# Division of PSUM evacuation between ScalarE and VectorE in the cross-attention batch loop, with the PE waits that rely on it

A Trainium2 kernel in raw Bass, reviewed for correctness before it was run.

## The reference

~~~python
import numpy as np
import jax
import jax.numpy as jnp
def _softmax(x, axis=-1):
    return jax.nn.softmax(x, axis=axis)
def _gelu(x):
    return jax.nn.gelu(x, approximate=True)
def _silu(x):
    return jax.nn.silu(x)
def _sigmoid(x):
    return jax.nn.sigmoid(x)
def _layernorm(x, axis=-1, eps=1e-05):
    m = jnp.mean(x, axis=axis, keepdims=True)
    v = jnp.var(x, axis=axis, keepdims=True)
    return (x - m) / jnp.sqrt(v + eps)
def _scatter_add(tgt, idx, src, axis=0):
    return tgt.at[idx].add(src)
def _segment_sum(src, seg, n):
    return jax.ops.segment_sum(src, seg, n)
kernel_name = 'mk_perceiver_d1_seqx_r2_f82b91'
def setup_inputs(seed: int=0):
    np.random.seed(seed)
    _w = jnp.asarray
    def _rec_inputs():
        import jax
        import jax.numpy as jnp
        _rk = jax.random.key(seed)
        x = 7.22e-05 + 1 * jax.random.normal(jax.random.fold_in(_rk, 1), (16, 64, 512), jnp.float32)
        _lenS = 64 - jax.random.randint(jax.random.fold_in(_rk, 7), (16,), 0, max(1, 64 // 4) + 1, jnp.int32)
        _lenS2 = 1601 - jax.random.randint(jax.random.fold_in(_rk, 8), (16,), 0, max(1, 1601 // 4) + 1, jnp.int32)
        _ctx_1024P = jax.random.normal(jax.random.fold_in(_rk, 11), (16, 16, 512), jnp.float32)
        _ctx_1024c = jax.random.dirichlet(jax.random.fold_in(_rk, 511), 0.3 * jnp.ones((16,), jnp.float32), (16, 1601))
        _ctx_1024t = jnp.einsum('bsk,bkd->bsd', _ctx_1024c, _ctx_1024P)
        _ctx_1024t = _ctx_1024t * jax.lax.rsqrt(jnp.mean(jnp.square(_ctx_1024t)) + 1e-12) * 0.953939
        ctx_1024 = 4.13588e-05 + 0.999923 * (_ctx_1024t + 0.3 * jax.random.normal(jax.random.fold_in(_rk, 611), (16, 1601, 512), jnp.float32))
        _validS = jnp.arange(64)[None, :] < _lenS[:, None]
        _validS2 = jnp.arange(1601)[None, :] < _lenS2[:, None]
        _causal = jnp.tril(jnp.ones((64, 64), dtype=bool))
        mask_1x1xSxS2_if1 = jnp.where(jnp.ones((1, 1, 64, 1601), dtype=bool), 1, 0).astype(jnp.int32)
        return (x, ctx_1024, mask_1x1xSxS2_if1)
    x, ctx_1024, mask_1x1xSxS2_if1 = _rec_inputs()
    def _L0_xattn_setup():
        import jax, jax.numpy as jnp
        import numpy as np
        D_MODEL = 512
        HEADS = 16
        D_K = D_MODEL // HEADS
        key = jax.random.key(seed)
        ks = jax.random.split(key, 12)
        B, S = (4, 1024)
        s = 1.0 / np.sqrt(D_MODEL)
        return {'q': jax.random.normal(ks[0], (B, S, D_MODEL), jnp.float32), 'k': jax.random.normal(ks[1], (B, S, D_MODEL), jnp.float32), 'v': jax.random.normal(ks[2], (B, S, D_MODEL), jnp.float32), 'mask': jnp.ones((1, 1, S, S), jnp.int32), 'w_q': jax.random.normal(ks[3], (D_MODEL, D_MODEL), jnp.float32) * s, 'b_q': jnp.zeros((D_MODEL,), jnp.float32), 'w_k': jax.random.normal(ks[4], (D_MODEL, D_MODEL), jnp.float32) * s, 'b_k': jnp.zeros((D_MODEL,), jnp.float32), 'w_v': jax.random.normal(ks[5], (D_MODEL, D_MODEL), jnp.float32) * s, 'b_v': jnp.zeros((D_MODEL,), jnp.float32), 'w_o': jax.random.normal(ks[6], (D_MODEL, D_MODEL), jnp.float32) * s, 'b_o': jnp.zeros((D_MODEL,), jnp.float32)}
    _L0_xattn_all = _L0_xattn_setup()
    _L0_xattn_in = {k: v for k, v in _L0_xattn_all.items() if k in ('w_q', 'b_q', 'w_k', 'b_k', 'w_v', 'b_v', 'w_o', 'b_o')}
    del _L0_xattn_all
    def _L0_attn_setup():
        import jax, jax.numpy as jnp
        import numpy as np
        MODEL_DIM = 512
        NUM_HEADS = 16
        D_K = MODEL_DIM // NUM_HEADS
        MAX_SEQ_LEN = 2048
        def _xavier(key, shape):
            fan_in, fan_out = (shape[1], shape[0])
            limit = np.sqrt(6.0 / (fan_in + fan_out)).astype(np.float32)
            return jax.random.uniform(key, shape, jnp.float32, -limit, limit)
        key = jax.random.key(seed)
        ks = jax.random.split(key, 6)
        x = jax.random.normal(ks[0], (2, 1024, MODEL_DIM), jnp.float32)
        wq = _xavier(ks[1], (MODEL_DIM, MODEL_DIM))
        wk = _xavier(ks[2], (MODEL_DIM, MODEL_DIM))
        wv = _xavier(ks[3], (MODEL_DIM, MODEL_DIM))
        wo = _xavier(ks[4], (MODEL_DIM, MODEL_DIM))
        bq = jnp.zeros((MODEL_DIM,), jnp.float32)
        bk = jnp.zeros((MODEL_DIM,), jnp.float32)
        bv = jnp.zeros((MODEL_DIM,), jnp.float32)
        bo = jnp.zeros((MODEL_DIM,), jnp.float32)
        half = D_K // 2
        theta = jnp.power(10000.0, jnp.arange(half, dtype=jnp.float32) * (-2.0 / D_K))
        angles = jnp.arange(MAX_SEQ_LEN, dtype=jnp.float32)[:, None] * theta[None, :]
        rot_cos = jnp.cos(angles)
        rot_sin = jnp.sin(angles)
        return {'x': x, 'wq': wq, 'bq': bq, 'wk': wk, 'bk': bk, 'wv': wv, 'bv': bv, 'wo': wo, 'bo': bo, 'rot_cos': rot_cos, 'rot_sin': rot_sin}
    _L0_attn_all = _L0_attn_setup()
    _L0_attn_in = {k: v for k, v in _L0_attn_all.items() if k in ('wq', 'bq', 'wk', 'bk', 'wv', 'bv', 'wo', 'bo', 'rot_cos', 'rot_sin')}
    del _L0_attn_all
    def _L0_ffn_setup():
        import jax, jax.numpy as jnp
        import numpy as np
        HIDDEN = 512
        INNER = 2048
        def _weight_quant(w):
            scale = 1.0 / jnp.clip(jnp.mean(jnp.abs(w)), 1e-05)
            wq = jnp.clip(jnp.round(w * scale), -1.0, 1.0) / scale
            return w + jax.lax.stop_gradient(wq - w)
        def _act_quant(x):
            scale = 127.0 / jnp.clip(jnp.max(jnp.abs(x), axis=-1, keepdims=True), 1e-05)
            xq = jnp.clip(jnp.round(x * scale), -128.0, 127.0) / scale
            return x + jax.lax.stop_gradient(xq - x)
        def _bitlinear(x, w):
            return jnp.einsum('bsi,oi->bso', _act_quant(x), _weight_quant(w))
        key = jax.random.key(seed)
        k0, k1, k2, k3 = jax.random.split(key, 4)
        x = jax.random.normal(k0, (4, 1024, HIDDEN), dtype=jnp.float32)
        w_gate = jax.random.normal(k1, (INNER, HIDDEN), dtype=jnp.float32) / np.sqrt(HIDDEN)
        w_up = jax.random.normal(k2, (INNER, HIDDEN), dtype=jnp.float32) / np.sqrt(HIDDEN)
        w_down = jax.random.normal(k3, (HIDDEN, INNER), dtype=jnp.float32) / np.sqrt(INNER)
        return {'x': x, 'w_gate': w_gate, 'w_up': w_up, 'w_down': w_down}
    _L0_ffn_all = _L0_ffn_setup()
    _L0_ffn_in = {k: v for k, v in _L0_ffn_all.items() if k in ('w_gate', 'w_up', 'w_down')}
    del _L0_ffn_all
    return {'x': x, 'ctx_1024': ctx_1024, 'mask_1x1xSxS2_if1': mask_1x1xSxS2_if1, 'L0_xattn_w_q': _L0_xattn_in['w_q'], 'L0_xattn_b_q': _L0_xattn_in['b_q'], 'L0_xattn_w_k': _L0_xattn_in['w_k'], 'L0_xattn_b_k': _L0_xattn_in['b_k'], 'L0_xattn_w_v': _L0_xattn_in['w_v'], 'L0_xattn_b_v': _L0_xattn_in['b_v'], 'L0_xattn_w_o': _L0_xattn_in['w_o'], 'L0_xattn_b_o': _L0_xattn_in['b_o'], 'L0_attn_wq': _L0_attn_in['wq'], 'L0_attn_bq': _L0_attn_in['bq'], 'L0_attn_wk': _L0_attn_in['wk'], 'L0_attn_bk': _L0_attn_in['bk'], 'L0_attn_wv': _L0_attn_in['wv'], 'L0_attn_bv': _L0_attn_in['bv'], 'L0_attn_wo': _L0_attn_in['wo'], 'L0_attn_bo': _L0_attn_in['bo'], 'L0_attn_rot_cos': _L0_attn_in['rot_cos'], 'L0_attn_rot_sin': _L0_attn_in['rot_sin'], 'L0_ffn_w_gate': _L0_ffn_in['w_gate'], 'L0_ffn_w_up': _L0_ffn_in['w_up'], 'L0_ffn_w_down': _L0_ffn_in['w_down']}
def reference(x, ctx_1024, mask_1x1xSxS2_if1, L0_xattn_w_q, L0_xattn_b_q, L0_xattn_w_k, L0_xattn_b_k, L0_xattn_w_v, L0_xattn_b_v, L0_xattn_w_o, L0_xattn_b_o, L0_attn_wq, L0_attn_bq, L0_attn_wk, L0_attn_bk, L0_attn_wv, L0_attn_bv, L0_attn_wo, L0_attn_bo, L0_attn_rot_cos, L0_attn_rot_sin, L0_ffn_w_gate, L0_ffn_w_up, L0_ffn_w_down):
    import jax
    import jax.numpy as jnp
    def _L0_xattn_ref(q, k, v, mask, w_q, b_q, w_k, b_k, w_v, b_v, w_o, b_o):
        import jax, jax.numpy as jnp
        import numpy as np
        D_MODEL = 512
        HEADS = 16
        D_K = D_MODEL // HEADS
        B, S, _ = q.shape
        def split_heads(x):
            return x.reshape(B, -1, HEADS, D_K).transpose(0, 2, 1, 3)
        query = split_heads(q @ w_q.T + b_q)
        key = split_heads(k @ w_k.T + b_k)
        value = split_heads(v @ w_v.T + b_v)
        scores = jnp.einsum('bhqd,bhkd->bhqk', query, key) / np.sqrt(D_K)
        scores = jnp.where(mask == 0, jnp.float32(-1000000000.0), scores)
        attn = jax.nn.softmax(scores, axis=-1)
        x = jnp.einsum('bhqk,bhkd->bhqd', attn, value)
        x = x.transpose(0, 2, 1, 3).reshape(B, S, D_MODEL)
        return x @ w_o.T + b_o
    def _L0_attn_ref(x, wq, bq, wk, bk, wv, bv, wo, bo, rot_cos, rot_sin):
        import jax, jax.numpy as jnp
        import numpy as np
        MODEL_DIM = 512
        NUM_HEADS = 16
        D_K = MODEL_DIM // NUM_HEADS
        MAX_SEQ_LEN = 2048
        def _xavier(key, shape):
            fan_in, fan_out = (shape[1], shape[0])
            limit = np.sqrt(6.0 / (fan_in + fan_out)).astype(np.float32)
            return jax.random.uniform(key, shape, jnp.float32, -limit, limit)
        b, t, m = x.shape
        h, d = (NUM_HEADS, m // NUM_HEADS)
        q = (x @ wq.T + bq).reshape(b, h, t, d)
        k = (x @ wk.T + bk).reshape(b, h, t, d)
        v = (x @ wv.T + bv).reshape(b, h, t, d)
        c = rot_cos[t]
        s = rot_sin[t]
        def rope(u):
            ur = u.reshape(b, h, t, d // 2, 2)
            re, im = (ur[..., 0], ur[..., 1])
            return jnp.stack([re * c - im * s, re * s + im * c], axis=-1).reshape(b, h, t, d)
        q, k = (rope(q), rope(k))
        scores = jnp.einsum('bhqd,bhkd->bhqk', q, k) / np.float32(np.sqrt(d))
        p = jax.nn.softmax(scores, axis=-1)
        o = jnp.einsum('bhqk,bhkd->bhqd', p, v)
        o = o.transpose(0, 2, 1, 3).reshape(b, t, m)
        return o @ wo.T + bo
    def _L0_ffn_ref(x, w_gate, w_up, w_down):
        import jax, jax.numpy as jnp
        import numpy as np
        HIDDEN = 512
        INNER = 2048
        def _weight_quant(w):
            scale = 1.0 / jnp.clip(jnp.mean(jnp.abs(w)), 1e-05)
            wq = jnp.clip(jnp.round(w * scale), -1.0, 1.0) / scale
            return w + jax.lax.stop_gradient(wq - w)
        def _act_quant(x):
            scale = 127.0 / jnp.clip(jnp.max(jnp.abs(x), axis=-1, keepdims=True), 1e-05)
            xq = jnp.clip(jnp.round(x * scale), -128.0, 127.0) / scale
            return x + jax.lax.stop_gradient(xq - x)
        def _bitlinear(x, w):
            return jnp.einsum('bsi,oi->bso', _act_quant(x), _weight_quant(w))
        gate = jax.nn.silu(_bitlinear(x, w_gate))
        up = _bitlinear(x, w_up)
        return _bitlinear(gate * up, w_down)
    x = x + _L0_xattn_ref(_layernorm(x, axis=-1), ctx_1024, ctx_1024, mask_1x1xSxS2_if1, L0_xattn_w_q, L0_xattn_b_q, L0_xattn_w_k, L0_xattn_b_k, L0_xattn_w_v, L0_xattn_b_v, L0_xattn_w_o, L0_xattn_b_o)
    x = x + _L0_attn_ref(_layernorm(x, axis=-1), L0_attn_wq, L0_attn_bq, L0_attn_wk, L0_attn_bk, L0_attn_wv, L0_attn_bv, L0_attn_wo, L0_attn_bo, L0_attn_rot_cos, L0_attn_rot_sin)
    x = x + _L0_ffn_ref(_layernorm(x, axis=-1), L0_ffn_w_gate, L0_ffn_w_up, L0_ffn_w_down)
    return x
_drawn_inputs = setup_inputs
def setup_inputs(seed=0):
    import zlib
    import numpy as np
    out = dict(_drawn_inputs(seed))
    spreads = {'L0_xattn_b_q': (0.0, 0.382),
     'L0_xattn_b_k': (0.0, 0.8),
     'L0_xattn_b_v': (0.0, 0.1),
     'L0_xattn_b_o': (0.0, 0.1),
     'L0_attn_bq': (0.0, 0.445),
     'L0_attn_bk': (0.0, 0.313),
     'L0_attn_bv': (0.0, 0.291),
     'L0_attn_bo': (0.0, 0.1)}
    factors = {}
    for name, (base, spread) in spreads.items():
        noise = np.random.default_rng([zlib.crc32(name.encode()), seed]).standard_normal(out[name].shape)
        drawn = base * np.exp(spread * noise) if base else spread * noise
        out[name] = jnp.asarray(drawn.astype(out[name].dtype))
    for name, factor in factors.items():
        out[name] = (out[name] * factor).astype(out[name].dtype)
    return out
~~~

## The kernel before

This version passed the check below.

Parts that the change does not touch are left out, as marked.

~~~python
from contextlib import ExitStack
import numpy as np
import concourse.bass as bass
import concourse.mybir as mybir
P = 128
B, S, D = 16, 64, 512
H, DK = 16, 32
S2 = 1601
FF = 2048
NC = D // DK
FFN_W = FF * D // 128
KC = D // P
ROWS = B * S
RT = ROWS // P
G = D // P
PAIRS = H // 2
CH = -(-S2 // P)
S2P = S2 + S2 % 2
SB = 4
SW = -(-S2P // (2 * SB)) * 2
S2W = SB * SW
TILE_CHUNKS = [3, 3, 3, 4]
TILES = len(TILE_CHUNKS)
TILE_OFF = [P * sum(TILE_CHUNKS[:j]) for j in range(TILES)]
TILE_COLS = [min(S2P, TILE_OFF[j] + P * TILE_CHUNKS[j]) - TILE_OFF[j] for j in range(TILES)]
TILE_MAX = max(TILE_COLS)
TILE_C0 = [sum(TILE_CHUNKS[:j]) for j in range(TILES)]
LATE_V = range(TILE_C0[-1], CH)
EARLY_K = range(0, 2)
BANK = 512
BIG = 3.0e38
MASKED = 1.0e9
PADDED = 4.0e9
EPS = 1e-5
QSCALE = float(DK) ** -0.5
MAGIC = 1.5 * 2.0 ** 23
# ... lines 37 to 40 left out
ALU = mybir.AluOpType
ACT = mybir.ActivationFunctionType
AX = mybir.AxisListType
def chunk_rows(c):
    return min(P, S2 - P * c)
class Ring:
    def __init__(self, banks, engines):
        self.banks, self.engines = banks, engines
# ... lines 49 to 69 left out
def build(nc, x, ctx, mask, xw_q, xb_q, xw_k, xb_k, xw_v, xb_v, xw_o, xb_o,
          aw_q, ab_q, aw_k, ab_k, aw_v, ab_v, aw_o, ab_o, rot_c, rot_s,
          w_gate, w_up, w_down, out):
    with ExitStack() as whole:
        def sem(name):
            return whole.enter_context(nc.semaphore(name))
        PS = whole.enter_context(nc.psum_tensor("PS", [P, 8, BANK], F32))
        base = -(-nc.sbuf_base // 32) * 32
        size = (nc.sbuf_usable_end - base) // 32 * 32
        whole.enter_context(nc.sbuf_tensor("slab", [P, size], mybir.dt.uint8))
        base = -(-base // 32) * 32
        class Area:
            def __init__(self, start, end=size):
                self.at, self.end = start, end
            def put(self, name, shape, dt=F32):
                n = int(np.prod(shape[1:])) * (2 if dt == BF16 else 4)
                t = nc.alloc_sbuf_tensor_at(name, shape, dt, offset=base + self.at)
                self.at += -(-n // 32) * 32
                assert self.at <= self.end, (name, self.at, self.end)
                return t
        fixed = Area(0)
        ident = fixed.put("ident", [P, P])
        featT = fixed.put("featT", [P, KC, ROWS])
        x_res_at = fixed.at
        x_res = fixed.put("x_res", [P, RT, D])
        key_weights = Area(x_res_at, fixed.at)
        wk_hi, wk_lo = (key_weights.put(n, [P, KC, D], F32R) for n in ("wk_hi", "wk_lo"))
        one = Area(fixed.at)
        wv_hi, wv_lo = one.put("wv_hi", [P, KC, D], F32R), one.put("wv_lo", [P, KC, D], F32R)
        c_at = one.at
        c_raw = [one.put(f"c_raw{i}", [P, KC, TILE_MAX]) for i in range(2)]
        c_hi = [one.put(f"c_hi{i}", [P, KC, TILE_MAX], F32R) for i in range(2)]
        low = Area(c_at)
        c_lo = [low.put(f"c_lo{i}", [P, KC, TILE_MAX], F32R) for i in range(2)]
        after_tiles = one.at
        kT_hi, kT_lo = one.put("kT_hi", [P, G, S2W], F32R), one.put("kT_lo", [P, G, S2W], F32R)
        v_at = one.at
        v_sb = one.put("v_sb", [P, CH, D])
        nmask = one.put("nmask", [P, S2W])
        any_key = one.put("any_key", [P, 1])
        row_on = one.put("row_on", [P, S])
        qblk_hi, qblk_lo = one.put("qblk_hi", [P, PAIRS, P], F32R), one.put("qblk_lo", [P, PAIRS, P], F32R)
        tick = one.put("tick", [P, 1])
        nmax, rsum, rinv = (one.put(n, [P, 2]) for n in ("nmax", "rsum", "rinv"))
        bk_col, bv_col, bq_col, bq_neg = (one.put(n, [P, G]) for n in ("bk_col", "bv_col", "bq_col", "bq_neg"))
        prob_at = one.at
        prob = [one.put(f"prob{i}", [P, S2W]) for i in range(2)]
        probT = [one.put(f"probT{i}", [P, CH, P]) for i in range(4)]
        pre = Area(prob_at)
        x_n = pre.put("x_n", [P, RT, D])
        w_raw = [pre.put(f"w_raw{i}", [P, KC, D]) for i in range(2)]
        stat, mv = pre.put("stat", [P, RT, 6]), pre.put("mv", [P, RT, 2])
        rt_ = [pre.put(f"rt{i}", [P, RT]) for i in range(5)]
        any_rep = pre.put("any_rep", [P, P])
        x_nT = Area(v_at).put("x_nT", [P, KC, ROWS])
        two = Area(fixed.at, after_tiles)
        aw = {n: two.put("aw_" + n, [P, KC, D]) for n in ("xo", "v", "q", "k")}
        bias_at = two.at
        bias_rep = {n: two.put("bias_" + n, [P, D]) for n in ("xo", "v", "o")}
        bq_c, bk_c, bq_s = (two.put(n, [P, NC]) for n in ("bq_c", "bk_c", "bq_s"))
        rc, rs, qgain = (two.put(n, [P, 1]) for n in ("rc", "rs", "qgain"))
        rsq = two.put("rsq", [P, 2])
        st2, mv2 = two.put("st2", [P, RT, 6]), two.put("mv2", [P, RT, 2])
        r2 = [two.put(f"r2_{i}", [P, RT]) for i in range(5)]
        m2, l2 = two.put("m2", [P, 2, 8]), two.put("l2", [P, 2, 8])
        rl2 = two.put("rl2", [P, 2, H, 4])
        wsum, wtot, wmean, wscale = (two.put(n, [P, 3]) for n in ("wsum", "wtot", "wmean", "wscale"))
        am, qs, dq = (two.put(n, [P, RT]) for n in ("am", "qs", "dq"))
        dq_gate, dq_up = two.put("dq_gate", [P, RT]), two.put("dq_up", [P, RT])
        am2, qs2, dq2 = (two.put(n, [P, RT]) for n in ("am2", "qs2", "dq2"))
        quarter = two.put("quarter", [P, 4])
        ident_b = two.put("ident_b", [P, P], BF16)
        vst_at = two.at
        vst = [two.put(f"vst{i}", [P, D]) for i in range(2)]
        late = Area(after_tiles)
        aw_out_at = late.at
        aw_out = late.put("aw_out", [P, KC, D])
        v2_at = late.at
        v2 = late.put("v2", [P, 2, 4, H, DK])
        kd = [late.put(f"kd{i}", [P, 2, 2, 4, S]) for i in range(2)]
        h_sb = late.put("h_sb", [P, RT, D])
        q2_at = late.at
        q2 = late.put("q2", [P, ROWS // 4, NC])
        k2 = late.put("k2", [P, ROWS // 4, NC])
        raw_a_at = late.at
        raw_a = late.put("raw_a", [P, FFN_W])
        tern_gate = late.put("tern_gate", [P, FFN_W], BF16)
        p2 = [Area(bias_at + i * 4 * D).put(f"p2_{i}", [P, 8, S]) for i in range(2)]
        pT2 = [Area(vst_at + i * 4 * D).put(f"pT2_{i}", [P, 4, P]) for i in range(2)]
        raw_up = Area(fixed.at, bias_at).put("raw_up", [P, FFN_W])
        terns = Area(q2_at, raw_a_at)
        tern_up, tern_down = terns.put("tern_up", [P, FFN_W], BF16), terns.put("tern_down", [P, FFN_W], BF16)
        hqT = Area(aw_out_at, v2_at).put("hqT", [P, KC, ROWS], BF16)
        small = Area(v2_at)
        q_tmp = [small.put(f"q_tmp{i}", [P, D]) for i in range(2)]
        hq = [small.put(f"hq{i}", [P, D], BF16) for i in range(2)]
        ffn = Area(raw_a_at, raw_a_at + 4 * FFN_W)
        gated = [ffn.put(f"gated{i}", [P, FF]) for i in range(2)]
        gq = [ffn.put(f"gq{i}", [P, FF], BF16) for i in range(2)]
        gqT = [ffn.put(f"gqT{i}", [P, FF // P, P], BF16) for i in range(2)]
        w_loaded = [sem(f"w_loaded{i}") for i in range(2)]
        x_loaded = sem("x_loaded")
        small_loaded = sem("small_loaded")
        mask_loaded = sem("mask_loaded")
        ident_zero = sem("ident_zero")
        consts_ready = sem("consts_ready")
        w_hi_ready, w_lo_ready = sem("w_hi_ready"), sem("w_lo_ready")
        ln_step = sem("ln_step")
        ln_sqrt = sem("ln_sqrt")
        x_normed = sem("x_normed")
        bias_ready = sem("bias_ready")
        mask_step = sem("mask_step")
        q_ready = sem("q_ready")
        c_loaded = [sem(f"c_loaded{i}") for i in range(2)]
        hi_ready, lo_ready = sem("hi_ready"), sem("lo_ready")
        tile_done = sem("tile_done")
        filled = sem("filled")
        emptied_act, emptied_dve = sem("emptied_act"), sem("emptied_dve")
        key_hi_ready = sem("key_hi_ready")
        qblk_zero = sem("qblk_zero")
        pads_ready = sem("pads_ready")
        ones_ready = sem("ones_ready")
        spread_step = sem("spread_step")
        qblk_ready = sem("qblk_ready")
        qk_done = sem("qk_done")
        capped = sem("capped")
        pv_done = sem("pv_done")
        o_taken = sem("o_taken")
        exp_done = sem("exp_done")
        rinv_ready = sem("rinv_ready")
        prob_ready = sem("prob_ready")
        emptied = {"act": emptied_act, "dve": emptied_dve}
        SB0 = 0
        OB = 7
        PRE_FILLS = [("x", t) for t in range(RT)] + [("q", g, h) for g in range(G) for h in range(2)] \
            + [("k", 0, g) for g in range(G)]
        pre_ring = Ring([4, 5, 6], ["dve" if f[0] == "k" else "act" if n % 2 == 0 else "dve"
                                    for n, f in enumerate(PRE_FILLS)])
        body_fills = {last: batch_fills(last) for last in (False, True)}
        NF = len(body_fills[False])
        ring = Ring([4, 5, 6], ["dve" if f[0] == "k" else "act" if n % 2 == 0 else "dve"
                                for n, f in enumerate(body_fills[False])])
        NE = {e: ring.engines.count(e) for e in ("act", "dve")}
        PRE_E = {e: pre_ring.engines.count(e) for e in ("act", "dve")}
        PRE_F = len(PRE_FILLS)
        PRE_K, NK = G, TILES * G
        def wait_bank_free(pe, b, n):
            if n >= 3:
                prev, back = n - 3, 0
            else:
                prev, back = max(m for m in range(NF) if m % 3 == n), 1
            e = ring.engines[prev]
            pe.wait_ge(emptied[e], b * NE[e] + (PRE_E[e] + ring.emptied(prev) - back * NE[e]))
        def wait_fill_emptied(eng, b, n):
            e = ring.engines[n]
            eng.wait_ge(emptied[e], b * NE[e] + (PRE_E[e] + ring.emptied(n)))
        def wait_filled(eng, b, n):
            eng.wait_ge(filled, b * NF + (PRE_F + n + 1))
        def by_bank(t):
            return t[:, :].rearrange("p (n c) -> p n c", n=SB)
        def scores_of(p):
            return PS[:, SB0:SB0 + SB, 0:SW]
        def split_products(pe, psum, pairs):
            n = len(pairs)
            for i, (lh, ll, rh, rl) in enumerate(pairs):
                pe.matmul(psum, lh, rh, start=(i == 0), stop=False)
                pe.matmul(psum, lh, rl, start=False, stop=False)
                last = pe.matmul(psum, ll, rh, start=False, stop=(i == n - 1))
            return last
        def key_fill(pe, bank, j, g):
            cols = TILE_COLS[j]
            gs = slice(g * P, (g + 1) * P)
            return split_products(pe, PS[:, bank, 0:cols], [
                (wk_hi[:, k, gs], wk_lo[:, k, gs], c_hi[j % 2][:, k, 0:cols], c_lo[j % 2][:, k, 0:cols])
                for k in range(KC)])
        def value_fill(pe, bank, j, c):
            m = chunk_rows(c)
            cs = slice((c - TILE_C0[j]) * P, (c - TILE_C0[j]) * P + m)
            return split_products(pe, PS[0:m, bank, :], [
                (c_hi[j % 2][:, k, cs], c_lo[j % 2][:, k, cs], wv_hi[:, k, :], wv_lo[:, k, :])
                for k in range(KC)])
        def pe_batch(pe, b, last):
            fills = body_fills[last]
            at = {f: n for n, f in enumerate(fills)}
            def scores(p):
                if p == 0:
                    pe.wait_ge(qblk_ready, b + 1)
                    wait_fill_emptied(pe, b, at[("k", TILES - 1, G - 1)])
                pe.wait_ge(capped, b * PAIRS + (p + 1))
                for q in range(SB):
                    keys_of = slice(q * SW, (q + 1) * SW)
                    mm = split_products(pe, PS[:, SB0 + q, 0:SW], [
                        (qblk_hi[:, p, :], qblk_lo[:, p, :], kT_hi[:, p // 2, keys_of], kT_lo[:, p // 2, keys_of])])
                mm.then_inc(qk_done, 1)
            def turn(p):
                pe.wait_ge(prob_ready, b * PAIRS + (p + 1))
                for q in range(4):
                    n = at[("t", p, q)]
                    wait_bank_free(pe, b, n)
                    for c in range(4 * q, min(4 * q + 4, CH)):
                        m = chunk_rows(c)
                        mm = pe.transpose(PS[0:m, ring.bank(n), (c % 4) * P:(c % 4) * P + P],
                                          prob[p % 2][:, c * P:c * P + m], ident[:, :])
                    mm.then_inc(filled, 1)
            def weigh(g, half):
                if half == 0:
                    for q in range(4):
                        wait_fill_emptied(pe, b, at[("t", 2 * g + 1, q)])
                    pe.wait_ge(o_taken, b * G + (g + 1))
                for c in (range(0, 7), range(7, CH))[half]:
                    m = chunk_rows(c)
                    for i in range(2):
                        p = 2 * g + i
                        mm = pe.matmul(PS[64 * i:64 * i + 64, OB, 0:P],
                                       v_sb[0:m, c, 64 * p:64 * p + 64], probT[p % 4][0:m, c, :],
                                       start=(c == 0), stop=(c == CH - 1))
                if half == 1:
                    mm.then_inc(pv_done, 1)
            def keys(j, groups):
                for g in groups:
                    n = at[("k", j, g)]
                    wait_bank_free(pe, b, n)
                    key_fill(pe, ring.bank(n), j, g).then_inc(filled, 1)
            def values(j, chunks):
                for c in chunks:
                    n = at[("v", j, c)]
                    wait_bank_free(pe, b, n)
                    value_fill(pe, ring.bank(n), j, c).then_inc(filled, 1)
            for j in range(TILES):
                if j:
                    pe.wait_ge(hi_ready, b * 2 * TILES + 2 * (j + 1))
                    pe.wait_ge(lo_ready, b * 2 * TILES + 2 * (j + 1))
                    keys(j, range(G))
                if j < TILES - 1:
                    values(j, range(TILE_C0[j], TILE_C0[j] + TILE_CHUNKS[j]))
            values(TILES - 1, LATE_V[0:1])
            scores(0)
            values(TILES - 1, LATE_V[1:2])
            for p in range(1, PAIRS):
                scores(p)
                values(TILES - 1, LATE_V[p + 1:p + 2])
                if p >= 3 and p % 2 == 0:
                    weigh((p - 3) // 2, 1)
                turn(p - 1)
                if p >= 3 and p % 2 == 1:
                    weigh((p - 3) // 2, 0)
            weigh(G - 2, 1)
            if not last:
                pe.wait_ge(hi_ready, b * 2 * TILES + 2 * (TILES + 1))
                pe.wait_ge(lo_ready, b * 2 * TILES + 2 * (TILES + 1))
                keys(0, EARLY_K)
            turn(PAIRS - 1)
            if not last:
                keys(0, range(EARLY_K[-1] + 1, G))
            weigh(G - 1, 0)
            weigh(G - 1, 1)
        def empty_key(eng_name, eng, src, j, g):
            cols = slice(TILE_OFF[j], TILE_OFF[j] + TILE_COLS[j])
            hi, lo = kT_hi[:, g, cols], kT_lo[:, g, cols]
            src = src[:, 0:TILE_COLS[j]]
            if eng_name == "act":
                return eng.activation(hi, src, ACT.Identity, bias=bk_col[:, g:g + 1])
            return eng.scalar_tensor_tensor(out=lo, in0=src, scalar=bk_col[:, g:g + 1], in1=hi.bitcast(F32),
                                            op0=ALU.add, op1=ALU.subtract)
        def copy(eng_name, eng, dst, src):
            if eng_name == "act":
                return eng.activation(dst, src, ACT.Copy)
            return eng.tensor_copy(dst, src)
        def fills_before_key(n):
            return sum(f[0] == "k" for f in body_fills[False][:n])
        def empty_fill(eng_name, eng, b, n, fill):
            kind, j, i = fill
            wait_filled(eng, b, n)
            if kind == "k":
                if j == 0:
                    eng.wait_ge(qk_done, b * PAIRS + PAIRS)
                key = PRE_K + 1 + fills_before_key(n)
                if eng_name == "act":
                    empty_key(eng_name, eng, PS[:, ring.bank(n), :], j, i).then_inc(key_hi_ready, 1)
                    return
                eng.wait_ge(key_hi_ready, b * NK + key)
                ins = empty_key(eng_name, eng, PS[:, ring.bank(n), :], j, i)
            elif kind == "v":
                if j == 0:
                    eng.wait_ge(pv_done, b * G + 1)
                m = chunk_rows(i)
                ins = copy(eng_name, eng, v_sb[0:m, i, :], PS[0:m, ring.bank(n), :])
            else:
                if j >= 4:
                    eng.wait_ge(pv_done, b * G + j // 2)
                else:
                    eng.wait_ge(pv_done, b * G + 1)
                if i < 3:
                    dst = probT[j % 4][:, 4 * i:4 * i + 4, :].rearrange("p c n -> p (c n)")
                    src = PS[:, ring.bank(n), :]
                else:
                    m = chunk_rows(CH - 1)
                    dst, src = probT[j % 4][0:m, CH - 1, :], PS[0:m, ring.bank(n), 0:P]
                ins = copy(eng_name, eng, dst, src)
            ins.then_inc(emptied[eng_name], 1)
        def side_batch(eng_name, eng, b, last):
            fills = body_fills[last]
            at = {f: n for n, f in enumerate(fills)}
            value_fills = [("v", TILES - 1, c) for c in LATE_V]
            def empty(which):
                for n, f in enumerate(fills):
                    if (ring.engines[n] == eng_name or f[0] == "k") and which(f):
                        empty_fill(eng_name, eng, b, n, f)
            def split(j, half=None):
                if half is None:
                    split(j, 0)
                    split(j, 1)
                    return
                ks = slice(half * KC // 2, (half + 1) * KC // 2)
                jj, nb = j % TILES, j // TILES
                cols = TILE_COLS[jj]
                hi = c_hi[jj % 2][:, ks, 0:cols]
                eng.wait_ge(tile_done_fill(b, j - 2)[0], tile_done_fill(b, j - 2)[1])
                if eng_name == "act":
                    eng.wait_ge(c_loaded[jj % 2], b * (16 * TILES // 2) + 16 * (nb * TILES // 2 + jj // 2 + 1))
                    eng.activation(hi, c_raw[jj % 2][:, ks, 0:cols], ACT.Copy).then_inc(hi_ready, 1)
                else:
                    eng.wait_ge(hi_ready, b * 2 * TILES + (2 * j + half + 1))
                    eng.tensor_tensor(c_lo[jj % 2][:, ks, 0:cols], c_raw[jj % 2][:, ks, 0:cols],
                                      hi.bitcast(F32), ALU.subtract).then_inc(lo_ready, 1)
            def tile_done_fill(b, j):
                n = at[("v", j, TILE_C0[j] + TILE_CHUNKS[j] - 1)]
                return filled, b * NF + (PRE_F + n + 1)
            def soften(p):
                if eng_name == "dve":
                    eng.wait_ge(qk_done, b * PAIRS + (p + 1))
                    if p >= 2:
                        wait_filled(eng, b, at[("t", p - 2, 3)])
                    eng.memset(tick[:, :], 0.0)
                    eng.tensor_tensor_reduce(by_bank(prob[p % 2]), scores_of(p), by_bank(nmask), 1.0, BIG,
                                             ALU.add, ALU.min, nmax[:, p % 2:p % 2 + 1]).then_inc(capped, 1)
                else:
                    eng.wait_ge(capped, b * PAIRS + (p + 2))
                    eng.activation(prob[p % 2][:, :], prob[p % 2][:, :], ACT.Exp, scale=-1.0,
# ... lines 409 to 417 left out
            def take_output(g):
                if eng_name == "act":
# ... lines 420 to 425 left out
                    ins.then_inc(o_taken, 1)
            empty(lambda f: f[0] == "v" and f[1] == 0)
            for j in range(1, TILES - 1):
                empty(lambda f, j=j: f[0] == "k" and f[1] == j)
                empty(lambda f, j=j: f == ("v", j, TILE_C0[j]))
                split(j + 1)
                empty(lambda f, j=j: f[0] == "v" and f[1] == j and f[2] > TILE_C0[j])
            empty(lambda f: f[0] == "k" and f[1] == TILES - 1)
            empty(lambda f: f in value_fills[0:1])
            soften(0)
            empty(lambda f: f in value_fills[1:2])
            normalise(0)
            for p in range(1, PAIRS):
                soften(p)
                empty(lambda f, p=p: f in value_fills[p + 1:p + 2])
                empty(lambda f, p=p: f[0] == "t" and f[1] == p - 1)
                normalise(p)
                if p in (3, 5) and not last:
                    split(TILES, (p - 3) // 2)
                if p >= 4 and p % 2 == 0:
                    take_output((p - 4) // 2)
            take_output(G - 2)
            if not last:
                empty(lambda f: f[0] == "k" and f[1] == 0 and f[2] in EARLY_K)
            empty(lambda f: f[0] == "t" and f[1] == PAIRS - 1)
            if not last:
                empty(lambda f: f[0] == "k" and f[1] == 0 and f[2] not in EARLY_K)
                split(TILES + 1)
                if eng_name == "dve":
# ... lines 455 to 473 left out
        def load_tile(sp, b, j):
            cols = TILE_COLS[j]
            src = ctx[b, :, :, TILE_OFF[j]:TILE_OFF[j] + cols] if isinstance(b, int) else \
                ctx[bass.ds(b, 1), :, :, TILE_OFF[j]:TILE_OFF[j] + cols].rearrange("o p k c -> p (o k) c")
            sp.dma_start(c_raw[j % 2][:, :, 0:cols], src).then_inc(c_loaded[j % 2], 16)
        def empty_pre(name, eng, n, f):
# ... lines 480 to 484 left out
            elif f[0] == "q":
                _, g, h = f
                dst = featT[:, g, h * BANK:(h + 1) * BANK]
                if name == "act":
                    eng.wait_ge(bias_ready, 1)
                    ins = eng.activation(dst, src, ACT.Identity, scale=-QSCALE, bias=bq_neg[:, g:g + 1])
                else:
                    ins = eng.tensor_scalar(dst, src, bq_col[:, g:g + 1], -QSCALE, ALU.add, ALU.mult)
            else:
                if name == "act":
                    eng.wait_ge(small_loaded, 48)
# ... lines 496 to 549 left out
        SMALL_LOADS = [(bias_rep["xo"], xb_o), (bias_rep["v"], ab_v), (bias_rep["o"], ab_o), (bq_c, ab_q),
                       (bk_c, ab_k), (rc, rot_c), (rs, rot_s)]
        SMALLS = len(SMALL_LOADS)
        v_scratch = nc.dram_tensor("v_scratch", [ROWS, D], F32).ap()
        SUM_STEPS, TOTAL_STEPS, SCALE_STEPS = [0, 5, 10], [1, 6, 11], [1, 6, 11]
        WEIGHT_STEPS, CLAMP_STEPS = [2, 7, 12], [2, 7, 12]
        FILLS2 = [("y", t, "dve") for t in range(RT)] + [("h", t, "act") for t in range(RT)] \
            + [("v", t, "dve") for t in range(RT)] + [("q", t, "act") for t in range(NC // 2)] \
            + [("k", t, "dve") for t in range(NC // 2)]
        ring2 = Ring([0, 1, 2, 3], [f[2] for f in FILLS2])
        FILLS3 = [("o", t, "act") for t in range(RT)] + [("z", t, "dve") for t in range(RT)] \
            + [("x", t, "act") for t in range(RT)]
        for t in range(RT + 1):
            if t < RT:
                FILLS3 += [(w, (t, n), e) for n in range(FF // BANK) for w, e in (("gate", "act"), ("up", "dve"))]
            if t >= 1:
                FILLS3 += [("g", (t - 1, n), "act") for n in range(2)] + [("down", t - 1, "dve")]
        ring3 = Ring([4, 5, 6, 7], [f[2] for f in FILLS3])
        at2 = {f[:2]: n for n, f in enumerate(FILLS2)}
        at3 = {f[:2]: n for n, f in enumerate(FILLS3)}
        V_READ = (B - 1) * NF + PRE_F + 1 + body_fills[True].index(("v", TILES - 1, CH - 1))
        K_READ = (B - 1) * NF + PRE_F + 1 + body_fills[True].index(("k", TILES - 1, G - 1))
        STEPS = 2 * PAIRS
        def pe_tail(pe):
# ... lines 574 to 581 left out
            pe.wait_ge(o_taken, B * G + 1)
            for n, (kind, t, _) in enumerate(FILLS2):
                ring_wait(ring2, emptied2, n)
                bank = PS[:, ring2.bank(n), :]
# ... lines 586 to 594 left out
                elif kind == "v":
# ... lines 596 to 598 left out
                    mm = chunks4(bank, lambda k: featT[:, k, rows], lambda k: aw["v"][:, k, :])
                else:
                    if t == 0:
                        pe.wait_ge(aw_loaded[kind], 16)
# ... lines 603 to 613 left out
            for st in range(STEPS + 2):
# ... lines 615 to 636 left out
                if st >= 2:
# ... lines 638 to 640 left out
                    if t == 0:
                        pe.wait_ge(v2_loaded, 64)
                    if t % 4 == 0 and t:
                        pe.wait_ge(o2_taken, t // 4)
                    for hh in range(2):
# ... lines 646 to 652 left out
                    mm.then_inc(pv2_done, 1)
            for n, (kind, t, _) in enumerate(FILLS3):
                ring_wait(ring3, emptied3, n)
                if n == 0:
# ... lines 657 to 676 left out
                elif kind in ("gate", "up"):
                    t, i = t
                    w = tern_gate if kind == "gate" else tern_up
                    if (t, i) == (0, 0):
                        pe.wait_ge(tern_ready, 1 if kind == "gate" else 2)
                        pe.wait_ge(emptied3["act"], ring3.emptied(at3[("x", RT - 1)]))
                    mm = chunks4(bank, lambda k: hqT[:, k, t * P:(t + 1) * P],
                                 lambda k: w[:, k * FF + i * BANK:k * FF + (i + 1) * BANK])
                elif kind == "g":
                    t, i = t
                    pe.wait_ge(gquantised, t + 1)
                    for c in range(8):
                        mm = pe.transpose(bank.bitcast(BF16)[:, c * P:(c + 1) * P],
                                          gq[t % 2][:, (8 * i + c) * P:(8 * i + c + 1) * P], ident_b[:, :])
                else:
                    if t == 0:
                        pe.wait_ge(tern_ready, 3)
# ... lines 694 to 698 left out
        def act_tail(act):
            act.wait_ge(ln2_step, RT + 2)
            act.activation(r2[1][:, :], r2[0][:, :], ACT.Sqrt).then_inc(ln2_sqrt, 1)
            for n, (kind, t, e) in enumerate(FILLS2):
                if e != "act":
                    continue
                src = PS[:, ring2.bank(n), :]
                if kind == "q" and t == 0:
                    act.wait_ge(gain_step, 4)
                act.wait_ge(filled2, n + 1)
                if kind == "h":
                    ins = act.activation(featT[:, :, t * P:(t + 1) * P], src.rearrange("p (k c) -> p k c", k=KC), ACT.Copy)
                else:
                    for half in range(2):
                        c = 2 * t + half
# ... lines 714 to 722 left out
            for st in range(STEPS + 1):
# ... lines 724 to 735 left out
                if st in WEIGHT_STEPS:
                    i = WEIGHT_STEPS.index(st)
                    scale_weights(i, raw_up if i == 1 else raw_a)
            for n, (kind, t, e) in enumerate(FILLS3):
                if kind == "x" and t == 0:
                    act.wait_ge(ln3_step, RT + 2)
                    act.activation(r2[1][:, :], r2[0][:, :], ACT.Sqrt).then_inc(ln3_sqrt, 1)
# ... lines 743 to 751 left out
                elif kind == "gate":
# ... lines 753 to 755 left out
                    ins = act.activation(gated[t % 2][:, i * BANK:(i + 1) * BANK], src, ACT.Silu,
                                         scale=dq_gate[:, t:t + 1])
                else:
                    t, i = t
                    ins = act.activation(gqT[t % 2][:, 8 * i:8 * i + 8, :].rearrange("p c r -> p (c r)"),
# ... lines 761 to 788 left out
        def dve_tail(dve):
            for n, (kind, t, e) in enumerate(FILLS2):
                if kind == "h" and t == 0:
                    dve.tensor_reduce(quarter[:, :], ident[:, :].rearrange("p (j c) -> p j c", j=4), AX.X,
                                      ALU.add).then_inc(quarter_ready, 1)
# ... lines 794 to 811 left out
                elif kind == "v":
# ... lines 813 to 815 left out
                    ins = dve.tensor_tensor(vst[t % 2][:, :], src, bias_rep["v"][:, :], ALU.add)
                else:
                    dve.wait_ge(filled2, n + 1)
                    for half in range(2):
# ... lines 820 to 854 left out
            for st in range(STEPS + 1):
# ... lines 856 to 865 left out
                if st >= 1:
# ... lines 867 to 871 left out
                    dve.reciprocal(rl2[:, u, 2 * hp:2 * hp + 2, :].rearrange("p h j -> p (h j)"),
                                   l2[:, t % 2, :]).then_inc(rl2_ready, 1)
                if st >= 6 and (st - 6) % 4 == 0:
                    take_outputs((st - 6) // 4)
                if st in SUM_STEPS:
                    i = SUM_STEPS.index(st)
                    weigh_up(i, raw_up if i == 1 else raw_a)
                if st in SCALE_STEPS:
                    weight_scale(SCALE_STEPS.index(st))
                if st in CLAMP_STEPS:
                    i = CLAMP_STEPS.index(st)
                    clamp_weights(i, raw_up if i == 1 else raw_a)
                    if i == 0:
                        ternary(0, raw_a, tern_gate)
# ... lines 886 to 888 left out
            ternary(2, raw_a, tern_down)
            for n, (kind, t, e) in enumerate(FILLS3):
                src = PS[:, ring3.bank(n), :]
                if kind == "x" and t == 0:
                    layernorm_stats(dve, x_res, emptied3["dve"], RT, st2, mv2, r2, ln3_step, ln3_sqrt, 1, 0)
                    for i in range(RT):
# ... lines 895 to 923 left out
                elif kind == "up":
# ... lines 925 to 930 left out
                    if i == FF // BANK - 1:
# ... lines 932 to 948 left out
                        dve.tensor_scalar(gq[t % 2][:, :], row, -MAGIC, 127.0, ALU.add,
                                          ALU.min).then_inc(gquantised, 1)
                else:
                    dve.wait_ge(filled3, n + 1)
                    dve.scalar_tensor_tensor(out=x_res[:, t, :], in0=src, scalar=dq2[:, t:t + 1],
# ... lines 954 to 988 left out
        def _(sp):
# ... lines 990 to 1002 left out
            def batch(b, last):
                fills = body_fills[last]
                for j in range(2, TILES if last else TILES + 2):
                    end = fills.index(("v", j - 2, TILE_C0[j - 2] + TILE_CHUNKS[j - 2] - 1))
                    sp.wait_ge(filled, b * NF + (PRE_F + end + 1))
                    load_tile(sp, b + j // TILES, j % TILES)
            with sp.Fori(0, B - 1) as b:
                batch(b, False)
            batch(B - 1, True)
            sync_tail(sp)
# ... lines 1013 to 1026 left out
        def _(act):
# ... lines 1028 to 1039 left out
            first_tile(1)
            for n, f in enumerate(PRE_FILLS):
                if pre_ring.engines[n] == "act" or f[0] == "k":
                    empty_pre("act", act, n, f)
            act.wait_ge(pv_done, 1)
            act.activation(row_on[:, :], PS[:, OB, 0:S], ACT.Copy).then_inc(o_taken, 1)
            with act.Fori(0, B - 1) as b:
                side_batch("act", act, b, False)
            side_batch("act", act, B - 1, True)
            act_tail(act)
        @block.vector
        def _(dve):
# ... lines 1052 to 1078 left out
            dve.tensor_scalar(any_rep[:, :], any_rep[:, :], any_key[:, 0:1], None, ALU.mult).then_inc(capped, 1)
            for n, f in enumerate(PRE_FILLS):
                if pre_ring.engines[n] == "dve":
                    empty_pre("dve", dve, n, f)
# ... lines 1083 to 1088 left out
            with dve.Fori(0, B - 1) as b:
                side_batch("dve", dve, b, False)
            side_batch("dve", dve, B - 1, True)
            dve_tail(dve)
        @block.tensor
        def _(pe):
            pe.wait_ge(consts_ready, 1)
            for n, f in enumerate(PRE_FILLS):
                if n >= 3:
                    e = pre_ring.engines[n - 3]
# ... lines 1099 to 1106 left out
                elif f[0] == "q":
# ... lines 1108 to 1115 left out
                    mm.then_inc(filled, 1)
                else:
                    pe.wait_ge(w_hi_ready, 1)
                    pe.wait_ge(w_lo_ready, 1)
# ... lines 1120 to 1128 left out
            with pe.Fori(0, B - 1) as b:
                pe_batch(pe, b, False)
            pe_batch(pe, B - 1, True)
            pe_tail(pe)
def kernel(**inputs):
# ... lines 1134 to 1140 left out
    def by_chunk(v):
        return np.ascontiguousarray(np.tile(v.reshape(NC, DK).T, (4, 1)))
    def rows(v):
        return np.ascontiguousarray(np.broadcast_to(v, (P, D)))
    def rotary(r):
        return np.ascontiguousarray(np.tile(np.repeat(r[S], 2), 4).reshape(P, 1))
# ... lines 1147 to 1164 left out
    }
    nc = bacc.Bacc("TRN2", target_bir_lowering=False, num_devices=1)
    args = [nc.dram_tensor("in_" + n, v.shape, mybir.dt.from_np(v.dtype), kind="ExternalInput").ap()
            for n, v in laid.items()]
    out = nc.dram_tensor("out_rows", (ROWS, D), F32, kind="ExternalOutput").ap()
# ... lines 1170 to 1173 left out
~~~

## The change

The change replaces the alternating split of bank evacuations with one chosen by the kind of fill. VectorE finishes every key fill, the even value chunks and the first quarter of each transposed probability block, while ScalarE takes the odd value chunks and the other three quarters. Since one engine then empties quarters 1 to 3 in order, PE waits only for quarters 0 and 3 before weighing the values. This balances the two engines and removes two semaphore waits per group.

~~~diff
--- before.py
+++ after.py
@@ -206,10 +206,10 @@
         pre_ring = Ring([4, 5, 6], ["dve" if f[0] == "k" else "act" if n % 2 == 0 else "dve"
                                     for n, f in enumerate(PRE_FILLS)])
         body_fills = {last: batch_fills(last) for last in (False, True)}
         NF = len(body_fills[False])
-        ring = Ring([4, 5, 6], ["dve" if f[0] == "k" else "act" if n % 2 == 0 else "dve"
-                                for n, f in enumerate(body_fills[False])])
+        ring = Ring([4, 5, 6], ["dve" if f[0] == "k" or (f[0] == "t" and f[2] == 0) or (f[0] == "v" and f[2] % 2 == 0)
+                                else "act" for f in body_fills[False]])
         NE = {e: ring.engines.count(e) for e in ("act", "dve")}
         PRE_E = {e: pre_ring.engines.count(e) for e in ("act", "dve")}
         PRE_F = len(PRE_FILLS)
         PRE_K, NK = G, TILES * G
@@ -272,9 +272,9 @@
                                           prob[p % 2][:, c * P:c * P + m], ident[:, :])
                     mm.then_inc(filled, 1)
             def weigh(g, half):
                 if half == 0:
-                    for q in range(4):
+                    for q in (0, 3):
                         wait_fill_emptied(pe, b, at[("t", 2 * g + 1, q)])
                     pe.wait_ge(o_taken, b * G + (g + 1))
                 for c in (range(0, 7), range(7, CH))[half]:
                     m = chunk_rows(c)
~~~

## The check

The check is the build for the chip, then a run in the instruction-level simulator with its race detector on. The run must end, and the outputs must be finite and agree with the reference within bounds. The ways it can end:

A. it passes
B. a data race: two accesses to the same memory (SBUF, PSUM or DRAM) that nothing orders, a PSUM bank conflict among them
C. a semaphore race: a wait that different increments can meet, or an increment or clear that is not ordered with a wait and can change what the wait sees
D. deadlock or hang: instructions wait on each other for ever, whether the build finds the cycle, the simulator stops, or the run times out
E. NaN or inf turns up in an output or on the way
F. wrong values: finite, but they differ from the reference by more than the check allows
G. a read of memory that was never written or still holds another tile's data, or an access out of bounds
H. the build refuses the kernel: no space, an operand or instruction that the hardware rules do not allow, or a check of the builder such as low-precision accumulation
I. the chip stops the program with an error

## The review, before the run

**Fill table.** The issue order in `pe_batch` fixes `body_fills[False]`:
- n 0–2 are v0–v2, 3–6 are k1, 7–9 are v3–v5, 10–13 are k2, 14–16 are v6–v8, and 17–20 are k3.
- v9, v10, v11 are 21–23, t0 is 24–27, and v12 is 28.
- t1 to t6 are 29–52, k(0,0) and k(0,1) are 53–54, t7 is 55–58, and k(0,2) and k(0,3) are 59–60.

NF is 61. The new rule gives VectorE 16 k, 7 v and 8 t, so NE["dve"] = 31. ScalarE gets 6 v and 24 t, so NE["act"] = 30. The pre fills give PRE_E of 12 (dve) and 8 (act).

**Bank reuse.** `wait_bank_free` looks up `ring.engines[prev]`, so it follows any assignment.
- For n = 0, 1, 2 the predecessors are 60 (dve), 58 (act) and 59 (dve). These are the same engines as before.
- In the first batch, the n = 0 wait requires all 12 VectorE pre evacuations. That also covers bank 5, last used by pre fill 19.
- Safe.

**Semaphore races.** Each `emptied` semaphore is incremented by one engine only, in program order. The loop offsets `b * NE[e]` use the new totals. Safe.

**Deadlock.** The swapped late values were followed through.
- v9 moves to act, ahead of `soften(0)`. v10 moves to dve, after `soften(0)`, whose scores PE issues earlier.
- v11 moves to act, after `soften(1)`. v12 moves to dve, after `soften(2)`.
- Each wait points to PE work issued earlier. No cycle was found.

**v_sb and probT overwrite.** v0 and v2 go to dve and v1 to act, so both engines still execute the `pv_done` wait for j == 0. The t fills keep their own `pv_done` waits. Safe.

**Key fills.** Both engines still process each k, with `key_hi_ready` ordering the halves. Unchanged.

**`weigh` in the looped batches.** PE waits for t(2g+1, 0) on dve and t(2g+1, 3) on act. Per the Trainium skill's "PSUM — Partial Sum Buffer", ScalarE and VectorE queues are strict FIFO. The act count for quarter 3 therefore covers quarters 1 and 2 and quarters 1 to 3 of the preceding t(2g). The dve wait at n = 29 also covers v12 at n = 28. Safe for b = 0 to 14.

**`weigh` in the last batch.** This place deserves the least trust. `ring` is built only from `body_fills[False]`, but `side_batch` and `wait_fill_emptied` index it with positions from `body_fills[last]`.
- With `last` true, PE skips `keys(0, EARLY_K)`, so t7 sits at n = 53–56 instead of 55–58. The `filled` counts require that compact numbering.
- `ring.engines[53:57]` belongs to k, k, t(7,0), t(7,1) of the other list, which is dve, dve, dve, act.
- So in batch 15 VectorE empties t(7,0), t(7,1) and t(7,2), and ScalarE empties only t(7,3).

For g = 3, `for q in (0, 3)` waits for n = 53 and n = 56.
- The VectorE threshold is 15·31 + 12 + 27 = 504. Fills 54 and 55 take the count to 505 and 506.
- The ScalarE threshold is 15·30 + 8 + 28 = 486. It says nothing about VectorE.
- The wait on `o_taken` is met by ScalarE's `take_output(2)`, which precedes t7.
- The bank wait for n = 56 names n = 53 again. Those for 54 and 55 name 51 and 52.

Nothing orders VectorE's copies into `probT[3][:, 4:12, :]` before the matmuls reading `probT[p % 4][0:m, c, :]` for c = 4 to 11. `weigh(3, 0)` reads chunks 4–6 with no further wait, and `weigh(3, 1)` adds none.

The old code waited for all four quarters, so the shifted index was harmless. The timing is also close: PE needs one small ScalarE copy, while VectorE still has two 512-column copies to make. Stale t3 probabilities could be read, but an ordering check reports the pair whatever the values are.

**Numerics, shapes, build.** Operands and instruction forms are unchanged. Only the engine running each plain copy moves.

A 4%, B 86%, C 1%, D 3%, E 0.5%, F 4%, G 1%, H 0.3%, I 0.2%

Forecast: B

## The result

The version failed with a data race.

~~~text
RaceCondition: Single-core race (core 0)
READ(probT3_83) without proper synchronization with prior op WRITE(probT3_83) which is DVE instruction #1468, but this READ is only synchronized with DVE instructions through #1467.
Prior Instruction I-1972 : DVE TensorCopy wait:S[pv_done]>=63 out=[dt.float32@probT3_83_set+512:[[1664, 128], [1, 512]]] in=[dt.float32@PS_set+2048:[[4096, 128], [1, 512]]]  update:S[emptied_dve]++1
Current Instruction I-4437 :  PE Matmult out=[dt.float32@PS_set+265728:[[4096, 64], [1, 128]]] in=[dt.float32@probT3_83_set+512:[[1664, 128], [1, 128]], dt.float32@v_sb_64_set+2496:[[6656, 128], [1, 64]]] start_tensor_calc=False stop_tensor_calc=False tile_size=(128, 64) tile_position=(0, 64) 
~~~

## The repair

A later version passed the same check. Against the failing version:

~~~diff
--- before.py
+++ after.py
@@ -201,32 +201,36 @@
         emptied = {"act": emptied_act, "dve": emptied_dve}
         SB0 = 0
         OB = 7
         PRE_FILLS = [("x", t) for t in range(RT)] + [("q", g, h) for g in range(G) for h in range(2)] \
             + [("k", 0, g) for g in range(G)]
         pre_ring = Ring([4, 5, 6], ["dve" if f[0] == "k" else "act" if n % 2 == 0 else "dve"
                                     for n, f in enumerate(PRE_FILLS)])
         body_fills = {last: batch_fills(last) for last in (False, True)}
         NF = len(body_fills[False])
-        ring = Ring([4, 5, 6], ["dve" if f[0] == "k" or (f[0] == "t" and f[2] == 0) or (f[0] == "v" and f[2] % 2 == 0)
-                                else "act" for f in body_fills[False]])
+        def by_dve(f):
+            return f[0] == "k" or (f[0] == "t" and f[2] == 0) or (f[0] == "v" and f[2] % 2 == 0)
+        rings = {last: Ring([4, 5, 6], ["dve" if by_dve(f) else "act" for f in body_fills[last]])
+                 for last in (False, True)}
+        ring = rings[False]
         NE = {e: ring.engines.count(e) for e in ("act", "dve")}
         PRE_E = {e: pre_ring.engines.count(e) for e in ("act", "dve")}
         PRE_F = len(PRE_FILLS)
         PRE_K, NK = G, TILES * G
-        def wait_bank_free(pe, b, n):
+        def wait_bank_free(pe, ring, b, n):
             if n >= 3:
-                prev, back = n - 3, 0
-            else:
-                prev, back = max(m for m in range(NF) if m % 3 == n), 1
-            e = ring.engines[prev]
-            pe.wait_ge(emptied[e], b * NE[e] + (PRE_E[e] + ring.emptied(prev) - back * NE[e]))
-        def wait_fill_emptied(eng, b, n):
+                wait_fill_emptied(pe, ring, b, n - 3)
+                return
+            before = rings[False]
+            prev = max(m for m in range(NF) if m % 3 == n)
+            e = before.engines[prev]
+            pe.wait_ge(emptied[e], b * NE[e] + (PRE_E[e] + before.emptied(prev) - NE[e]))
+        def wait_fill_emptied(eng, ring, b, n):
             e = ring.engines[n]
             eng.wait_ge(emptied[e], b * NE[e] + (PRE_E[e] + ring.emptied(n)))
         def wait_filled(eng, b, n):
             eng.wait_ge(filled, b * NF + (PRE_F + n + 1))
         def by_bank(t):
             return t[:, :].rearrange("p (n c) -> p n c", n=SB)
         def scores_of(p):
             return PS[:, SB0:SB0 + SB, 0:SW]
         def split_products(pe, psum, pairs):
@@ -243,63 +247,63 @@
                 (wk_hi[:, k, gs], wk_lo[:, k, gs], c_hi[j % 2][:, k, 0:cols], c_lo[j % 2][:, k, 0:cols])
                 for k in range(KC)])
         def value_fill(pe, bank, j, c):
             m = chunk_rows(c)
             cs = slice((c - TILE_C0[j]) * P, (c - TILE_C0[j]) * P + m)
             return split_products(pe, PS[0:m, bank, :], [
                 (c_hi[j % 2][:, k, cs], c_lo[j % 2][:, k, cs], wv_hi[:, k, :], wv_lo[:, k, :])
                 for k in range(KC)])
         def pe_batch(pe, b, last):
-            fills = body_fills[last]
+            fills, ring = body_fills[last], rings[last]
             at = {f: n for n, f in enumerate(fills)}
             def scores(p):
                 if p == 0:
                     pe.wait_ge(qblk_ready, b + 1)
-                    wait_fill_emptied(pe, b, at[("k", TILES - 1, G - 1)])
+                    wait_fill_emptied(pe, ring, b, at[("k", TILES - 1, G - 1)])
                 pe.wait_ge(capped, b * PAIRS + (p + 1))
                 for q in range(SB):
                     keys_of = slice(q * SW, (q + 1) * SW)
                     mm = split_products(pe, PS[:, SB0 + q, 0:SW], [
                         (qblk_hi[:, p, :], qblk_lo[:, p, :], kT_hi[:, p // 2, keys_of], kT_lo[:, p // 2, keys_of])])
                 mm.then_inc(qk_done, 1)
             def turn(p):
                 pe.wait_ge(prob_ready, b * PAIRS + (p + 1))
                 for q in range(4):
                     n = at[("t", p, q)]
-                    wait_bank_free(pe, b, n)
+                    wait_bank_free(pe, ring, b, n)
                     for c in range(4 * q, min(4 * q + 4, CH)):
                         m = chunk_rows(c)
                         mm = pe.transpose(PS[0:m, ring.bank(n), (c % 4) * P:(c % 4) * P + P],
                                           prob[p % 2][:, c * P:c * P + m], ident[:, :])
                     mm.then_inc(filled, 1)
             def weigh(g, half):
                 if half == 0:
                     for q in (0, 3):
-                        wait_fill_emptied(pe, b, at[("t", 2 * g + 1, q)])
+                        wait_fill_emptied(pe, ring, b, at[("t", 2 * g + 1, q)])
                     pe.wait_ge(o_taken, b * G + (g + 1))
                 for c in (range(0, 7), range(7, CH))[half]:
                     m = chunk_rows(c)
                     for i in range(2):
                         p = 2 * g + i
                         mm = pe.matmul(PS[64 * i:64 * i + 64, OB, 0:P],
                                        v_sb[0:m, c, 64 * p:64 * p + 64], probT[p % 4][0:m, c, :],
                                        start=(c == 0), stop=(c == CH - 1))
                 if half == 1:
                     mm.then_inc(pv_done, 1)
             def keys(j, groups):
                 for g in groups:
                     n = at[("k", j, g)]
-                    wait_bank_free(pe, b, n)
+                    wait_bank_free(pe, ring, b, n)
                     key_fill(pe, ring.bank(n), j, g).then_inc(filled, 1)
             def values(j, chunks):
                 for c in chunks:
                     n = at[("v", j, c)]
-                    wait_bank_free(pe, b, n)
+                    wait_bank_free(pe, ring, b, n)
                     value_fill(pe, ring.bank(n), j, c).then_inc(filled, 1)
             for j in range(TILES):
                 if j:
                     pe.wait_ge(hi_ready, b * 2 * TILES + 2 * (j + 1))
                     pe.wait_ge(lo_ready, b * 2 * TILES + 2 * (j + 1))
                     keys(j, range(G))
                 if j < TILES - 1:
                     values(j, range(TILE_C0[j], TILE_C0[j] + TILE_CHUNKS[j]))
             values(TILES - 1, LATE_V[0:1])
@@ -331,19 +335,19 @@
                 return eng.activation(hi, src, ACT.Identity, bias=bk_col[:, g:g + 1])
             return eng.scalar_tensor_tensor(out=lo, in0=src, scalar=bk_col[:, g:g + 1], in1=hi.bitcast(F32),
                                             op0=ALU.add, op1=ALU.subtract)
         def copy(eng_name, eng, dst, src):
             if eng_name == "act":
                 return eng.activation(dst, src, ACT.Copy)
             return eng.tensor_copy(dst, src)
         def fills_before_key(n):
             return sum(f[0] == "k" for f in body_fills[False][:n])
-        def empty_fill(eng_name, eng, b, n, fill):
+        def empty_fill(eng_name, eng, ring, b, n, fill):
             kind, j, i = fill
             wait_filled(eng, b, n)
             if kind == "k":
                 if j == 0:
                     eng.wait_ge(qk_done, b * PAIRS + PAIRS)
                 key = PRE_K + 1 + fills_before_key(n)
                 if eng_name == "act":
                     empty_key(eng_name, eng, PS[:, ring.bank(n), :], j, i).then_inc(key_hi_ready, 1)
                     return
@@ -362,25 +366,25 @@
                 if i < 3:
                     dst = probT[j % 4][:, 4 * i:4 * i + 4, :].rearrange("p c n -> p (c n)")
                     src = PS[:, ring.bank(n), :]
                 else:
                     m = chunk_rows(CH - 1)
                     dst, src = probT[j % 4][0:m, CH - 1, :], PS[0:m, ring.bank(n), 0:P]
                 ins = copy(eng_name, eng, dst, src)
             ins.then_inc(emptied[eng_name], 1)
         def side_batch(eng_name, eng, b, last):
-            fills = body_fills[last]
+            fills, ring = body_fills[last], rings[last]
             at = {f: n for n, f in enumerate(fills)}
             value_fills = [("v", TILES - 1, c) for c in LATE_V]
             def empty(which):
                 for n, f in enumerate(fills):
                     if (ring.engines[n] == eng_name or f[0] == "k") and which(f):
-                        empty_fill(eng_name, eng, b, n, f)
+                        empty_fill(eng_name, eng, ring, b, n, f)
             def split(j, half=None):
                 if half is None:
                     split(j, 0)
                     split(j, 1)
                     return
                 ks = slice(half * KC // 2, (half + 1) * KC // 2)
                 jj, nb = j % TILES, j // TILES
                 cols = TILE_COLS[jj]
                 hi = c_hi[jj % 2][:, ks, 0:cols]
~~~

## Which parts matter

Each of these was run through the same check:

- only the part of the repair at lines 210 to 211 (from `ring = Ring([4, 5, 6], ["dve" if f[0] == "k" or (f[0] == "t" and f[2] `) of the failing version: failed with a data race, as before

## Why

**The fault.** The engine table has one entry per fill of the looped batches:

`ring = Ring([4, 5, 6], ["dve" if f[0] == "k" or (f[0] == "t" and f[2] == 0) ... for f in body_fills[False]])`

`pe_batch` and `side_batch` number fills from `body_fills[last]` but look the engine up in that table. The looped list has 61 fills, with k(0,0) and k(0,1) at 53 and 54 and t7 at 55 to 58. In batch 15 the key fills k(0,0) to k(0,3) are absent, so t7 sits at 53 to 56. Those positions of the table read dve, dve, dve, act. VectorE therefore empties t(7,0), t(7,1) and t(7,2), and ScalarE empties only t(7,3).

The second hunk, `for q in (0, 3):`, rests on one engine emptying quarters 1 to 3 in order. For `weigh(3, 0)` in batch 15, where no later fill's bank wait covers quarters 1 and 2, it yields two waits:
- position 53, `emptied_dve` ≥ 15·31 + 12 + 27 = 504, which t(7,0) meets;
- position 56, `emptied_act` ≥ 15·30 + 8 + 28 = 486, which t(7,3) meets.

VectorE's increments 505 and 506, for t(7,1) and t(7,2), are not awaited by PE before `weigh(3, 0)` and `weigh(3, 1)` read those chunks. The bank waits do not help: those for positions 54 to 56 name 51 to 53.

**The message decoded.**
- The write waits for `S[pv_done]>=63`, which is 15·4 + 7 // 2, so b = 15.
- `probT3` at +512 is chunk 4, so the write is t(7,1). Its source `PS_set+2048` is bank 4, the bank of position 54.
- The read writes `PS_set+265728` = 64·4096 + 7·512, which is bank 7 from partition 64, so i = 1. `v_sb` at +2496 = 4·512 + 448 is chunk 4 of pair 7.
- "Synchronized with DVE instructions through #1467" against a write at #1468 fits a wait that stops at t(7,0).

**What the repair does.** It builds `rings` for both lists and selects `rings[last]` in `pe_batch` and `side_batch`. Batch 15 then has t(7,0) on VectorE and quarters 1 to 3 on ScalarE. PE waits for 504 and for 15·30 + 8 + 30 = 488, and the second covers all three ScalarE quarters. This orders the accesses, so it is a cure. The two-quarter wait stays in the repaired version, which passed.

Lines 210 to 211 alone failed as before. They define the second table but leave `ring = rings[False]` in use everywhere, so nothing changes. The selections in the two batch functions are the active lines.

By arithmetic, not run, both are needed. With `pe_batch` alone, PE would wait for 488 while ScalarE reaches only 486 in batch 15, and hang. With `side_batch` alone, 486 would be met by t(7,1), leaving t(7,2) and t(7,3) unordered.

The `ring` parameters carry the choice to the helpers. `before = rings[False]` in `wait_bank_free` is needed alongside: positions 58 to 60 do not exist in the 57-entry table, and a batch that follows another always follows a looped one. For n ≥ 3, calling `wait_fill_emptied` is the same arithmetic as before. `by_dve` only names the rule.

A smaller edit, not run, is to restore `for q in range(4)` and leave the table alone. Batch 15 would then wait for 506 and 486, which covers all four quarters; VectorE would keep the extra copies there.

**Not settled.** The run stopped at the first pair, so the t(7,2) overlap (chunks 8 to 11) is counted from code, not reported.

## On a chip

Yes, it could do harm: PE could read `probT[3]` chunks 4 to 11 of the last batch while VectorE is still copying, and so use old probabilities for pair 7 without an error. This rests on the code and on the Trainium skill's "Trainium Architecture — The Big Picture", which says engines run in parallel, ordered only by semaphores, and calls unsynced access to the same memory a real hazard. No chip run is shown, so how often the timing would go wrong is unknown.

## The review in hindsight

The review was right, and the deciding step was to check the engine table separately for the last batch: "`ring` is built only from `body_fills[False]`, but `side_batch` and `wait_fill_emptied` index it with positions from `body_fills[last]`." It had already found `weigh` safe for b = 0 to 14 and did not carry that over to batch 15.

The numbers then match the tool. The review put t(7,1) at position 54 on VectorE with threshold 504 just before it; the message names a VectorE copy into chunk 4 from bank 4, one instruction past the last one waited for. It also gave the reason the older version survived, namely that waiting for all four quarters made the shifted index harmless. It closed the other paths, `o_taken` and the bank waits for positions 54 to 56, before concluding. No real flaw stands out.

## What to carry to other kernels

When a wait is dropped because "one engine does these in order", check that the engine assignment holds in every variant of the loop body, above all a peeled last trip with fewer items. A table built from one item list and indexed with positions from another can be harmless while every item is waited for, and becomes a race once one wait stands for several. When such a table is split per variant, the issuing side and the waiting side must choose the same one; defining the second table without using it changed nothing here.
